# A change to a kernel

A Trainium2 kernel in raw Bass. Each change is traced through the code before it is run; then its result is given, and at the end why.

## The inputs

From the reference program:

~~~python
kernel_name = 'mk_xattn_ffn_d1_seqx_r4_c7e211'
~~~

The reference program's inputs, by name, type and shape:

~~~text
x: float32 [4, 512, 1024]
ctx_4096: float32 [4, 64, 1024]
L0_xattn_Wq: float32 [1536, 1024]
L0_xattn_Wk: float32 [384, 1024]
L0_xattn_Wv: float32 [384, 1024]
L0_xattn_Wo: float32 [1024, 1536]
L0_ffn_w_gate: float32 [2752, 1024]
L0_ffn_w_up: float32 [2752, 1024]
L0_ffn_w_down: float32 [1024, 2752]
~~~

## The kernel

This version passes the check below. Parts that the changes do not touch are left out, as marked.

~~~python
from contextlib import ExitStack
import concourse.bass as bass
from concourse import mybir
ALU = mybir.AluOpType
ACT = mybir.ActivationFunctionType
F32 = mybir.dt.float32
F16 = mybir.dt.float16
BF16 = mybir.dt.bfloat16
AX = mybir.AxisListType
P = 128
B = 4
T = 512
C = 64
S = T + C
D = 1024
KD = D // P
HD = 96
KV = 4
G = 4
H = KV * G
TT = T // P
ST = TT + 1
# ... lines 23 to 28 stand in the diff
I = 2752
QI = I // B
GU = 11
GU_LAST = 2 * QI - (GU - 1) * P
DN = 2
IC = -(-I // P)
# ... lines 35 to 37 left out
MAGIC = 1.5 * 2.0 ** 23
TILES = B * TT
# ... lines 40 to 46 stand in the diff
HEADS = (0, 1, 3, 2)
CUT = 11 * P
HALF = QC * D // 2
# ... lines 50 to 76 left out
def step_order(j, b):
    work = [("PV", j - 2, t) for t in range(ST)] if j >= 2 else []
    work += [("X", u, i) for u in side_work(j, b) for i in range(parts(u))]
    total, done, order, k = sum(cost(o) for o in work), 0, [], 0
# ... lines 81 to 91 left out
    return PRO if b is None else [o[1] for o in batch_order(b) if o[0] == "X" and o[2] == 0]
# ... lines 93 to 99 left out
OUT_USES = [(b, kv, h) for b in range(B) for kv in range(KV) for h in range(2)]
# ... lines 101 to 116 left out
def filled_at(b, u):
    return END[b, ("X", u, parts(u) - 1)]
NG_UNITS = B * NUNIT
def halves_of(u):
    return 1 if u < GU else 2
# ... lines 122 to 132 left out
def staged_items():
    items = sorted(weight_units() + split_items())
    return [(0.0, i) for i in (("wv", 0), ("wv", 1), ("q", 0, 1), ("q", 0, 2))] + items
STAGE = staged_items()
ITEM = {i: n for n, (_, i) in enumerate(STAGE)}
# ... lines 138 to 193 stand in the diff
    pool = []
    for b in range(B):
        for o in batch_order(b):
            t = END[b, o]
# ... lines 198 to 216 stand in the diff
                    dve.append((t + 0.1, "add", b, u))
                else:
                    act.append((t + 0.1, "evac", b, u))
                    dve.append((t + 1.6, "evac", b, u))
# ... lines 221 to 230 left out
    sp += [(1.0, "move_q", None, 0), (END[0, ("X", LATE_KEYS[-1], 1)] + 4.0, "move_k", None)]
    sp += [(filled_at(B - 1, VALUES[-1]) + 1.0, "first_gates")]
    for n, use in enumerate(QUERY_USES):
        if direct(use):
# ... lines 235 to 241 stand in the diff
    return b, ("WO", kv, TT - 1, h)
ACT_ORDER, DVE_ORDER, POOL_ORDER, SP_ORDER = engine_events()
def splits_before(n, slot):
    return sum(1 for i, use in enumerate(QUERY_USES[:n]) if not direct(use) and i % 2 == slot)
def loads_before(use):
    n = QUERY[use]
    return sum(1 for i, u in enumerate(QUERY_USES[:n]) if direct(u) and i % 2 == n % 2)
# ... lines 249 to 254 left out
class Kept:
    def __init__(self, nc, ctx):
        def sb(name, shape, dt):
            return ctx.enter_context(nc.sbuf_tensor(name, shape, dt))
        self.ident = sb("ident", [P, P], F32)
        self.minus_half = sb("minus_half", [P, TT], F32)
        self.s_w = sb("s_w", [P, B * NUNIT], F32)
# ... lines 262 to 268 stand in the diff
        def sem(name):
            return ctx.enter_context(nc.semaphore(name))
# ... lines 271 to 277 left out
        stats = sb("stats", [P, 2, 6], F32)
# ... lines 279 to 288 left out
        p_f = sb("p_f", [P, NF, S], F32)
        p_nat = sb("p_nat", [P, NN, 2 * S], F16)
        pT = sb("pT", [P, 2, PB, T], F16)
        early = pT[:].rearrange("p j m t -> p (j m t)").bitcast(F32)
        early_wk, early_wq = early[:, 0:3072], early[:, 3072:3072 + D]
# ... lines 294 to 307 stand in the diff
        ps_o = psum("ps_o", [P, 512], F32)
# ... lines 309 to 313 left out
        w_in_s = [sem(f"w_in_s{i}") for i in range(2)]
# ... lines 315 to 320 stand in the diff
        w_turned = sem("w_turned")
# ... lines 322 to 332 left out
        g_done = sem("g_done")
# ... lines 334 to 339 stand in the diff
        ev_hi = sem("ev_hi")
# ... lines 341 to 343 left out
        ctx_hi = sem("ctx_hi")
# ... lines 345 to 354 stand in the diff
        acc_done = sem("acc_done")
# ... lines 356 to 358 left out
        def filled(eng, use):
            eng.wait_ge(g_done, AT[use] + 1)
        def evacuated(eng, use):
            kind = use[1][0]
            if kind == "WO":
                eng.wait_ge(acc_done, ADDED[use] + 1)
            elif kind == "V":
                eng.wait_ge(v_done, VALUE[use] + 1)
            else:
                eng.wait_ge(ev_lo, SPLIT[use] + 1)
# ... lines 369 to 372 left out
        def halves(b, t):
# ... lines 374 to 376 left out
        def head(b, j):
            return b * H + j
        def tile(b, j, t):
            return head(b, j) * TT + t
        def group_of(j):
            return j // G, HEADS[j % G]
        def out_rows(j):
            kv, g = group_of(j)
            if g == G - 1:
                return o3[0:HD, 0, :], o3[0:HD, 1, :]
            return o2[0:HD, kv % 2, 0, g, :], o2[0:HD, kv % 2, 1, g, :]
        def scores(t):
# ... lines 389 to 394 stand in the diff
                cols = slice(a[0] * HALF, (a[0] + 1) * HALF)
                return wv_hi[:, cols], wv_lo[:, cols]
            if kind == "q":
                slot = (a[0] * QC + a[1]) % 2
                return wq2[:, slot, 0, :], wq2[:, slot, 1, :]
            return wo2[:, a[1], 0, :], wo2[:, a[1], 1, :]
        def split_from(n):
            return w_in[:, n % 2, 0:split_to(n)[0].shape[-1]]
# ... lines 403 to 410 left out
        def turn_blocks(k):
            g, h = TURNS[k]
            wide = g % NUNIT >= GU
            return (0, CUT // P) if wide else ((k % 2) * D, KD)
        def queries_ready(eng, b, kv, g):
            src = None if b == 0 and kv == 0 else (b - 1 if kv == 0 else b)
            if g == G - 1:
                eng.wait_ge(q_moved, (head(b, 0) // G + kv + 1) * QC * EV)
            else:
                evacuated(eng, (src, ("Q", kv, g)))
        @block.sync
# ... lines 422 to 428 stand in the diff
                    rows, cols = unit_shape(u)
                    src = (w_gu[q * 2 * QI + u * P:q * 2 * QI + u * P + rows, :] if u < GU
                           else w_dn[q * DN * P + (u - GU) * P:q * DN * P + (u - GU + 1) * P, :])
                elif kind == "wv":
                    rows, cols, src = P, HALF, wvT[:, a[0] * HALF:(a[0] + 1) * HALF]
                elif kind == "q":
                    rows, cols, src = P, D, wqT[a[0], :, a[1] * D:(a[1] + 1) * D]
                else:
                    rows, cols, src = P, HALF, woT[a[0], :, a[1] * HALF:(a[1] + 1) * HALF]
# ... lines 438 to 444 stand in the diff
                else:
                    sp.dma_start(wo_c[a[0], a[1]], wo2[:, a[1], :, :]).then_inc(wo_kept[a[1]], EV)
            def cache_first():
                sp.wait_ge(e_out, 1)
                sp.dma_start(wq_c[0, 0], wq2[:, 0, :, :]).then_inc(wq_kept[0], EV)
            def query_w(n):
# ... lines 451 to 453 left out
                sp.dma_start(wq2[:, slot, :, :], wq_c[kv, c]).then_inc(wq_in[slot], EV)
            def out_w(n):
                _, kv, h = OUT_USES[n]
                filled(sp, out_done(n - 2))
                sp.wait_ge(wo_kept[h], KV * EV)
                sp.dma_start(wo2[:, h, :, :], wo_c[kv, h]).then_inc(wo_in[h], EV)
# ... lines 460 to 466 stand in the diff
                    sp.wait_ge(w_stored[(k + 1) % 2], stores_before(k, (k + 1) % 2) * EV)
# ... lines 468 to 471 left out
            def keep(k):
# ... lines 473 to 479 left out
            def tokens(b, t):
# ... lines 481 to 486 left out
            def turn_tokens(b, t):
# ... lines 488 to 491 left out
                sp.dma_start_transpose(xnT[:, :, t * P:(t + 1) * P], halves(b, t)).then_inc(xn_turned[t], EV)
            def context(b):
                if b is not None:
                    sp.wait_ge(x_lo_s, tile_no(b, 2) + 1)
                sp.dma_start(ctx_in, ctxT[0 if b is None else b + 1]).then_inc(ctx_in_s, EV)
            def residual(b):
                sp.wait_ge(x2_out, b * 2 * EV)
                sp.wait_ge(x_lo_s, TT)
                sp.dma_start(x_acc[:], x[b * T:(b + 1) * T, :].rearrange("(t p) d -> p t d", p=P)).then_inc(acc_in, EV)
            def turn_p(b, j, t):
                if t == 0 and head(b, j) >= 2:
                    sp.wait_ge(pv_done, head(b, j) - 1)
# ... lines 504 to 518 stand in the diff
                    sp.dma_start(q2[32 * c:32 * c + 32, kv % 2, :, G - 1, :], q2[HD:P, kv % 2, :, c, :]).then_inc(
                        q_moved, EV)
            def move_k(b):
                evacuated(sp, keys_use(0 if b is None else b + 1, QC - 1))
                for c in range(QC):
                    sp.dma_start(k2[32 * c:32 * c + 32, :, G - 1, :], k2[HD:P, :, c, :]).then_inc(k_moved, EV)
            def move_o(b, kv):
                sp.wait_ge(o_lo_s, head(b, kv * G + HEADS.index(G - 1)) + 1)
                for c in range(QC):
                    sp.dma_start(o2[HD:P, kv % 2, :, c, :], o3[32 * c:32 * c + 32, :, :]).then_inc(o_moved, EV)
            def store_x(b, h):
                sp.wait_ge(acc_done, ADDED[b, ("WO", KV - 1, TT - 1, h)] + 1)
                c = slice(h * 512, (h + 1) * 512)
                sp.dma_start(x2[b * T:(b + 1) * T, c].rearrange("(t p) d -> p t d", p=P), x_acc[:, :, c]).then_inc(
                    x2_out, EV)
            def first_gates():
# ... lines 535 to 539 left out
                sp.dma_start(w_first[:, 0:GU * D].rearrange("p (u c) -> p u c", u=GU),
# ... lines 541 to 547 stand in the diff
            stage(0)
            tokens(None, 1)
# ... lines 550 to 552 left out
            sp.dma_start(early_wq, wqT[0, :, 0:D]).then_inc(e_in[0], EV)
            sp.dma_start(early_wk, wkT).then_inc(e_in[1], EV)
# ... lines 555 to 563 left out
            for i in range(2):
                sp.wait_ge(w_stored[i], stores_before(len(TURNS), i) * EV)
# ... lines 566 to 569 left out
        def _(pool):
# ... lines 571 to 575 left out
            def power(b, t):
# ... lines 577 to 579 left out
            def tokens_lo(b, t):
                pool.wait_ge(x_hi_s, tile_no(b, t) + 1)
                nc.gpsimd.tensor_tensor(halves(b, t)[:, D:2 * D], token_tile(b, t), halves(b, t)[:, 0:D],
                                        ALU.subtract).then_inc(x_lo_s, 1)
            def context_lo(b):
                n = 1 if b is None else b + 2
                pool.wait_ge(ctx_hi, n)
# ... lines 587 to 601 stand in the diff
                tokens_lo(None, t)
            for _, what, *a in POOL_ORDER:
                run[what](*a)
        @block.tensor
        def _(pe):
# ... lines 607 to 631 left out
            def v_proj(use, part, n):
                b, (_, s) = use
                if b is None:
                    if part == 0 and s < TT:
# ... lines 636 to 642 stand in the diff
                o = bank(use)[0:rows, 0:KV * HD]
                t = slice(s * P, s * P + rows)
                ws = [(c, slice(c * KV * HD, (c + 1) * KV * HD)) for c in chunks(part, n)]
                three(o, [(xnT_hi[:, c, t], xnT_lo[:, c, t], wv_hi[:, w], wv_lo[:, w]) for c, w in ws],
                      part == 0, part == n - 1)
            def q_proj(use, part, n):
                b, (_, kv, q) = use
                slot = (kv * QC + q) % 2
                if part == 0:
                    if direct(use):
                        pe.wait_ge(wq_in[slot], loads_before(use) * EV + EV)
# ... lines 654 to 660 stand in the diff
                    claim(use)
                o = bank(use)
                ws = [(c, slice(c * P, (c + 1) * P)) for c in chunks(part, n)]
                three(o[:], [(wq2[:, slot, 0, w], wq2[:, slot, 1, w], xnT_hi[:, c, 0:T], xnT_lo[:, c, 0:T]) for c, w in ws],
                      part == 0, part == n - 1)
            def out_proj(use, part, n):
                b, (_, kv, t, h) = use
                if t == 0 and h == 0:
                    pe.wait_ge(o_lo_s, head(b, (kv + 1) * G))
                    pe.wait_ge(o_moved, (b * KV + kv + 1) * QC * EV)
                if t == 0:
# ... lines 672 to 678 stand in the diff
                three(bank(use)[:], [(o2[:, kv % 2, 0, c, ts], o2[:, kv % 2, 1, c, ts], wo2[:, h, 0, w], wo2[:, h, 1, w])
                                     for c, w in enumerate(ws)], True, True)
            def score_tile(b, j, t):
                kv, g = group_of(j)
                if t == 0:
                    queries_ready(pe, b, kv, g)
                    if kv == G - 1:
                        pe.wait_ge(k_moved, (b + 1) * QC * EV)
                    elif j % G == 0:
                        evacuated(pe, keys_use(b, kv))
                if tile(b, j, t) >= 2:
                    pe.wait_ge(p_done, tile(b, j, t) - 1)
# ... lines 691 to 697 left out
            def pv_tile(b, j, t):
                kv = j // G
                if t == 0:
# ... lines 701 to 707 stand in the diff
                p = pT[:, j % 2, :, :]
# ... lines 709 to 712 left out
                else:
                    mm.then_inc(pv_done, 1)
# ... lines 715 to 720 left out
            for b in range(B):
                for kind, *a in batch_order(b):
# ... lines 723 to 726 left out
                    else:
                        u, part = a
                        unit[u[0]]((b, u), part, parts(u))
        @block.scalar
        def _(act):
            DOWN = 1.0 / W_UP
            def w_split(n):
# ... lines 734 to 739 left out
                    act.wait_ge(wq_kept[i % 2], splits_before(i, i % 2) * EV)
# ... lines 741 to 747 stand in the diff
                nc.scalar.activation(hi, src, ACT.Copy, scale=W_UP).then_inc(e_up, 1)
            def lift(g, h):
                n = ITEM["w", g]
# ... lines 751 to 753 left out
                nc.scalar.activation(w, w, ACT.Copy, bias=MAGIC, scale=w_inv[0:rows, :]).then_inc(w_up, 1)
            def evac(b, u):
                use = (b, u)
                filled(act, use)
                if u[0] == "Q":
                    nc.scalar.activation(q2[:, u[1] % 2, 0, u[2], :], bank(use)[:], ACT.Copy,
                                         scale=DOWN * SCALE).then_inc(ev_hi, 1)
                elif u[0] == "K":
                    _, c, h, *_ = u
                    nc.scalar.activation(k2[:, 0, c, h * (S // 2):(h + 1) * (S // 2)], bank(use)[:, 0:S // 2], ACT.Copy,
                                         scale=DOWN).then_inc(ev_hi, 1)
                else:
# ... lines 766 to 768 left out
                    ins = nc.scalar.activation(v_hi[0:rows, s, :, :], src, ACT.Copy)
                    if s == TT:
                        ins = nc.scalar.activation(v_hi[rows:2 * rows, s, :, :], src, ACT.Copy)
# ... lines 772 to 798 stand in the diff
                    act.wait_ge(xn_turned[(t - 2) % TT], b * EV + (2 * EV if t >= 2 else EV))
                nc.scalar.activation(halves(b, t)[:, 0:D], token_tile(b, t), ACT.Copy).then_inc(x_hi_s, 1)
            def context_hi(b):
                act.wait_ge(ctx_in_s, EV if b is None else (b + 2) * EV)
# ... lines 803 to 809 stand in the diff
            w_split(0)
            tokens_hi(None, 0)
            w_split(1)
# ... lines 813 to 825 left out
            for _, what, *a in ACT_ORDER:
                run[what](*a)
        @block.vector
        def _(dve):
# ... lines 830 to 837 stand in the diff
                nc.vector.scalar_tensor_tensor(lo, src, W_UP, hi, ALU.mult, ALU.subtract).then_inc(e_out, 1)
            def norm_stats(b, t):
                first = tile_no(b, t) * 4
                dve.wait_ge(x_in[t], EV if b is None else b * EV + 2 * EV)
                for h in range(2):
                    nc.vector.bn_stats(stats[:, h, :], token_tile(b, t)[:, h * 512:(h + 1) * 512]).then_inc(ln_st, 1)
                dve.wait_ge(ln_st, first + 2)
                dve.nop(nofuse=True)
                nc.vector.bn_aggr(mean_var[:, t, :], stats[:]).then_inc(ln_st, 1)
                dve.wait_ge(ln_st, first + 3)
                nc.vector.tensor_scalar(var_eps[:, t:t + 1], mean_var[:, t, 1:2], EPS, None, ALU.add).then_inc(ln_st, 1)
            def norm_tokens(b, t):
                dve.wait_ge(ln_pow, tile_no(b, t) + 1)
                nc.vector.tensor_scalar(token_tile(b, t), token_tile(b, t), mean_var[:, t, 0:1], rstd[:, t:t + 1],
                                        ALU.subtract, ALU.mult).then_inc(ln_y, 1)
            def evac(b, u):
                use = (b, u)
                if u[0] == "V":
# ... lines 856 to 858 left out
                    nc.vector.tensor_tensor(v_lo[0:rows, s, :, :],
                                            bank(use)[0:rows, 0:KV * HD].rearrange("p (k d) -> p k d", k=KV),
                                            v_hi[0:rows, s, :, :], ALU.subtract).then_inc(v_done, 1)
                    return
                dve.wait_ge(ev_hi, SPLIT[use] + 1)
                if u[0] == "Q":
                    _, kv, q = u
                    nc.vector.scalar_tensor_tensor(q2[:, kv % 2, 1, q, :], bank(use)[:], DOWN * SCALE,
                                                   q2[:, kv % 2, 0, q, :], ALU.mult, ALU.subtract).then_inc(ev_lo, 1)
                else:
                    _, c, h, *_ = u
                    s = slice(h * (S // 2), (h + 1) * (S // 2))
                    nc.vector.scalar_tensor_tensor(k2[:, 1, c, s], bank(use)[:, 0:S // 2], DOWN, k2[:, 0, c, s],
                                                   ALU.mult, ALU.subtract).then_inc(ev_lo, 1)
            def row_max(b, j, t):
# ... lines 874 to 893 stand in the diff
                halves = halves_of(g % NUNIT)
                s = s_w[0:rows, g:g + 1]
# ... lines 896 to 902 stand in the diff
                    return
                dve.wait_ge(w_small, smalls(g, halves))
                if halves == 2:
# ... lines 906 to 908 left out
                nc.vector.tensor_scalar(s, w_amax[0:rows, 0:1], 1.0 / QMAX, S_MIN, ALU.mult, ALU.max).then_inc(w_small, 1)
                dve.wait_ge(w_small, smalls(g + 1, -1))
                nc.vector.reciprocal(w_inv[0:rows, :], s).then_inc(w_small, 1)
# ... lines 912 to 918 stand in the diff
            def add_out(b, u):
                use = (b, u)
                _, kv, t, h = u
# ... lines 922 to 926 left out
                xs = x_acc[:, t, h * 512:(h + 1) * 512]
# ... lines 928 to 934 stand in the diff
            nc.vector.memset(s_w[:], 1.0)
            norm_stats(None, 0)
            w_split(0)
# ... lines 938 to 957 left out
def ffn_phase(nc, x2, gu_q, dn_q, kept, out):
# ... lines 959 to 962 left out
    with ExitStack() as ctx:
        def sb(name, shape, dt):
            return ctx.enter_context(nc.sbuf_tensor(name, shape, dt))
        def sem(name):
            return ctx.enter_context(nc.semaphore(name))
# ... lines 968 to 972 left out
        w_gu = sb("w_gu_sb", [P, (B - 1) * GU, KD, P], BF16)
        w_dn = sb("w_dn_sb", [P, B * DN, IC, P], BF16)
# ... lines 975 to 985 left out
        stats = sb("stats2", [P, 2, 6], F32)
# ... lines 987 to 1035 left out
        def _(sp):
# ... lines 1037 to 1089 left out
        def _(pool):
            def power(t):
# ... lines 1092 to 1098 left out
        def _(pe):
# ... lines 1100 to 1143 left out
        def _(act):
# ... lines 1145 to 1173 left out
        def _(dve):
# ... lines 1175 to 1245 left out
            def h_part(t, turned=None):
# ... lines 1247 to 1250 left out
                nc.vector.tensor_scalar(h_max[:], h_max[:], sx[:], 1.0 / QMAX, ALU.mult, ALU.mult).then_inc(h_small, 1)
# ... lines 1252 to 1254 left out
                nc.vector.reciprocal(h_inv[:], sh_next[:]).then_inc(h_small, 1)
                dve.wait_ge(h_small, s + 16)
                nc.vector.tensor_scalar(h_mul[:], h_inv[:], sx[:], None, ALU.mult).then_inc(h_small, 1)
                dve.wait_ge(h_small, s + 17)
                nc.vector.tensor_scalar(h_sb[:], h_sb[:], h_mul[:], MAGIC, ALU.mult, ALU.add).then_inc(h_small, 1)
                dve.wait_ge(h_small, s + 18)
                if turned is not None:
                    dve.wait_ge(h_turned, turned)
                nc.vector.tensor_scalar(h_int[:, 0:I], h_sb[:], MAGIC, None, ALU.subtract).then_inc(h_q, 1)
# ... lines 1264 to 1267 left out
            def result(t):
                dve.wait_ge(sh_set, t + 1)
                for h in range(2):
                    c = slice(h * 512, (h + 1) * 512)
                    dve.wait_ge(d_done, t * 2 + (h + 1))
                    nc.vector.scalar_tensor_tensor(u_sb[:, h, :], ps_d[h][:], sh[:], s_dn[:, c], ALU.mult,
                                                   ALU.mult).then_inc(d_read, 1)
# ... lines 1275 to 1277 left out
                    nc.vector.tensor_tensor(x_res[:, c], u_sb[:, h, :], x_res[:, c], ALU.add).then_inc(r_done, 1)
# ... lines 1279 to 1304 left out
def kernel_program(nc, x, ctxT, wqT, wkT, wvT, woT, w_gu, w_dn, out):
# ... lines 1306 to 1317 stand in the diff
    import concourse.bacc as _bacc
# ... lines 1319 to 1335 left out
    part = lambda w, q, a, e: w[q * QI + a:q * QI + e]
# ... lines 1337 to 1345 left out
~~~

## The check

Each version is built for the chip and then run in the instruction-level simulator with its race detector on. The run must end, and the outputs must be finite and agree with the reference within bounds. A version can fail by a data race, a semaphore race, a deadlock, NaN or inf, wrong values, a read of memory that it has not written, or a refusal by the build. The simulator fills memory that was never written with NaN and refuses most reads of bytes that still belong to an earlier tile. The race detector takes semaphore waits and drains, with what follows from them, as order. Queue order serves between TensorE's matmuls and transposes, except in the row-tile case below; on another engine it does not order a compute instruction's write after an earlier compute instruction's read, whatever the distance. It also counts as data races, when nothing orders them, two engines on one PSUM bank and 32-partition quadrant, reads included; two matmuls from different row tiles of one tiling mode into one bank and quadrant; and two Pool instructions in which different Q7 cores both read or both write the same 16 partitions, the cores being counted from each operand's start partition. A wait on an engine's compute instruction covers its earlier compute instructions. Most reads of SBUF or PSUM bytes last written under another tensor's name are refused, padding included.

## Change 1, to the kernel above

~~~diff
--- before.py
+++ after.py
@@ -23,6 +23,7 @@
 QC = 3
 EPS = 1e-5
 W_UP = 2.0 ** 6
+P_UP = 2.0 ** 9
 SCALE = float(HD) ** -0.5
 NG = 3
 EV = 16
@@ -40,7 +41,7 @@
 NUNIT = GU + DN
 def unit_shape(n):
     return (P if n < GU - 1 else GU_LAST, D) if n < GU else (P, I)
-NF = 2
+NF = 4
 NN = 4
 PB = 9
 STEPS = H + 2
@@ -138,56 +139,67 @@
 FIRST = 4
 def item_halves(i):
     return halves_of(i[1] % NUNIT) if i[0] == "w" else 1
-def ups(i, half=0):
-    return sum(item_halves(k) for _, k in STAGE[:ITEM[i]]) + half + 1
-def freed(n):
-    return ups(STAGE[n][1], item_halves(STAGE[n][1]) - 1)
+def lifts(g, half=0):
+    return sum(halves_of(i % NUNIT) for i in range(g)) + half + 1
+def split_no(n):
+    return sum(1 for _, i in STAGE[:n + 1] if i[0] != "w")
 def smalls(g, k):
     return sum(2 * halves_of(i % NUNIT) + 1 for i in range(g)) + k
 TURNS = [(g, h) for g in range(NG_UNITS) for h in range(halves_of(g % NUNIT))]
 def stores_before(k, parity):
     return (k - parity + 1) // 2
+LAND = 6.0
+TOKEN_LEAD, TOKEN_STEP = 15.0, 9.0
 def stage_events():
     act, dve, sp = [], [], []
-    done = {}
+    done, split, lifted, turned, kept = {0: 0.0, 1: 0.0, 2: 0.0, 3: 0.0}, 0.0, 0.0, [0.0], [0.0, 0.0]
     for n, (t, i) in enumerate(STAGE):
         if n < FIRST:
-            done[n] = 0.0
             continue
         load = max(done[n - 2] + 1.0, t - 24.0)
         sp.append((load, "stage", n))
-        t = max(t, load + 5.0)
-        if i[0] == "w":
-            g = i[1]
-            if item_halves(i) == 1:
-                dve += [(t, "scale", g, 0), (t + 6.0, "round", g, 0)]
-                act.append((t + 3.0, "lift", g, 0))
-                sp += [(t + 8.0, "turn", TURNS.index((g, 0))), (t + 12.0, "keep", TURNS.index((g, 0)))]
-                done[n] = t + 6.5
-            else:
-                k = TURNS.index((g, 0))
-                dve += [(t, "scale", g, 0), (t + 3.0, "scale", g, 1), (t + 9.0, "round", g, 0), (t + 15.0, "round", g, 1)]
-                act += [(t + 6.0, "lift", g, 0), (t + 9.0, "lift", g, 1)]
-                sp += [(t + 10.5, "turn", k), (t + 15.0, "keep", k), (t + 16.5, "turn", k + 1), (t + 21.0, "keep", k + 1)]
-                done[n] = t + 15.5
-        else:
+        t = max(t, load + LAND + 1.0)
+        if i[0] != "w":
+            t = split = max(t, split + 3.0)
             act.append((t, "split", n))
             dve.append((t + 2.5, "split", n))
-            sp.append((t + 4.5, "cache", n))
-            done[n] = t + 4.0
+            sp.append((t + 6.0, "cache", n))
+            done[n] = t + 5.0
+            continue
+        g, halves = i[1], item_halves(i)
+        t = max(t, lifted + 1.5)
+        for h in range(halves):
+            dve.append((t, "scale", g, h))
+            t += 3.0
+        for h in range(halves):
+            act.append((t, "lift", g, h))
+            t += 3.0
+        lifted = t
+        t -= 3.0 * (halves - 1)
+        for h in range(halves):
+            k = TURNS.index((g, h))
+            t = max(t, turned[-1] + LAND)
+            dve.append((t, "round", g, h))
+            wide = halves == 2 or (k and halves_of(TURNS[k - 1][0] % NUNIT) == 2)
+            t = max(t + 2.5, (kept[-1] if wide else kept[-2]) + LAND)
+            sp += [(t, "turn", k), (t + LAND, "keep", k)]
+            turned.append(t)
+            kept.append(t + LAND)
+        done[n] = t
     return act, dve, sp
 def token_events(b):
-    q = filled_at(b, ("Q", KV - 1, QC - 1)) - 12.0
+    q = filled_at(b, ("Q", KV - 1, QC - 1)) - TOKEN_LEAD
     act, dve, pool, sp = [], [], [], []
     for t in range(TT):
-        s = q + 8.0 * t
-        sp += [(s - 7.0, "tokens", b, t), (s + 11.0, "turn_tokens", b, t)]
-        dve += [(s, "stats", b, t), (s + 4.0, "norm", b, t)]
-        pool += [(s + 2.5, "power", b, t), (s + 8.0, "tokens_lo", b, t)]
-        act.append((s + 5.5, "tokens_hi", b, t))
-    sp.append((q + 25.0, "context", b))
-    act.append((q + 31.0, "context_hi", b))
-    pool.append((q + 32.5, "context_lo", b))
+        s = q + TOKEN_STEP * t
+        sp += [(s - 8.0, "tokens", b, t), (s + 16.0, "turn_tokens", b, t)]
+        dve += [(s, "stats", b, t), (s + 8.0, "norm", b, t)]
+        pool += [(s + 2.5, "power", b, t), (s + 12.0, "tokens_lo", b, t)]
+        act.append((s + 9.5, "tokens_hi", b, t))
+    s = q + TOKEN_STEP * 2 + 16.0
+    sp.append((s, "context", b))
+    act.append((s + 8.0, "context_hi", b))
+    pool.append((s + 9.5, "context_lo", b))
     return act, dve, pool, sp
 def engine_events():
     act, dve, sp = stage_events()
@@ -198,19 +210,16 @@
             if o[0] == "S":
                 j, k = o[1:]
                 dve.append((t + 0.1, "max", b, j, k))
-                act.append((t + 1.0, "exp", b, j, k))
-                pool.append((t + 3.0, "low", b, j, k))
-                sp.append((t + 5.0, "turn_p", b, j, k))
-                if k == TT - 1:
-                    dve.append((t + 3.3, "invert", b, j))
-                    sp += [(t + 3.8, "inv_out", b, j), (t + 6.5, "inv_in", b, j)]
+                dve.append((t + 2.0, "invert", b, j, k))
+                act += [(t + 1.0, "exp", b, j, k), (t + 2.4, "high", b, j, k)]
+                pool.append((t + 3.1, "low", b, j, k))
+                sp.append((t + 6.0, "turn_p", b, j, k))
             elif o[0] == "PV" and o[2] == TT:
                 j = o[1]
-                dve.append((t + 0.1, "normalise", b, j))
-                act.append((t + 1.4, "out_hi", b, j))
-                pool.append((t + 2.2, "out_lo", b, j))
+                act.append((t + 0.1, "out_hi", b, j))
+                dve.append((t + 0.9, "out_lo", b, j))
                 if HEADS[j % G] == G - 1:
-                    sp.append((t + 4.0, "move_o", b, j // G))
+                    sp.append((t + 2.5, "move_o", b, j // G))
             elif o[0] == "X" and o[2] == parts(o[1]) - 1:
                 u = o[1]
                 if u[0] == "WO":
@@ -235,7 +244,7 @@
             sp.append((filled_at(*QUERY_USES[n - 2]) + 0.3, "query_w", n))
     for n, (b, kv, h) in enumerate(OUT_USES):
         if b:
-            sp.append((filled_at(*out_done(n - 2)) + 0.3, "out_w", n))
+            sp.append((filled_at(*out_done(n - 2)) + 1.5, "out_w", n))
     return [sorted(e, key=lambda x: x[0]) for e in (act, dve, pool, sp)]
 def out_done(n):
     b, kv, h = OUT_USES[n]
@@ -262,7 +271,7 @@
         self.w_first = sb("w_first", [P, 4 * QC * D], BF16)
         self.w_first_in = ctx.enter_context(nc.semaphore("w_first_in"))
         self.x2_out = ctx.enter_context(nc.semaphore("x2_out"))
-def attention_phase(nc, x, ctxT, wqT, wkT, wvT, woT, w_gu, w_dn, x2, inv_d, wq_c, wo_c, gu_q, dn_q, kept):
+def attention_phase(nc, x, ctxT, wqT, wkT, wvT, woT, w_gu, w_dn, x2, wq_c, wo_c, gu_q, dn_q, kept):
     with ExitStack() as ctx:
         def sb(name, shape, dt):
             return ctx.enter_context(nc.sbuf_tensor(name, shape, dt))
@@ -294,14 +303,12 @@
         ctx_in = xc[:, 0, 0:KD * C].rearrange("p (k c) -> p k c", k=KD)
         o2 = sb("o2", [P, 2, 2, QC, T], F16)
         o3 = sb("o3", [P, 2, T], F16)
-        o_tmp = sb("o_tmp", [P, T], F32)
-        inv_sum = sb("inv_sum", [P, 2, T], F32)
         w_int = sb("w_int", [P, CUT], BF16)
         w_t = sb("w_t", [P, 2 * D], BF16)
         small = sb("small", [P, 48], F32)
         mean_var = small[:, 0:8].rearrange("p (t c) -> p t c", t=TT)
         var_eps, rstd = small[:, 8:12], small[:, 12:16]
-        sums, inv_col, neg_max = [small[:, a:a + 8].rearrange("p (j t) -> p j t", j=2) for a in (16, 24, 32)]
+        sums, inv_sum, neg_max = [small[:, a:a + 8].rearrange("p (j t) -> p j t", j=2) for a in (16, 24, 32)]
         w_amax, w_inv = small[:, 40:42], small[:, 42:43]
         ps_g = [psum(f"ps_g{i}", [P, 512], F32) for i in range(NG)]
         ps_s = [psum(f"ps_s{i}", [P, 1024], F32) for i in range(2)]
@@ -315,6 +322,8 @@
         e_in = [sem(f"e_in{i}") for i in range(2)]
         e_up = sem("e_up")
         e_out = sem("e_out")
+        h_up = sem("h_up")
+        h_out = sem("h_out")
         w_up = sem("w_up")
         w_out = sem("w_out")
         w_small = sem("w_small")
@@ -334,6 +343,8 @@
         s_done = sem("s_done")
         mx_done = sem("mx_done")
         p_done = sem("p_done")
+        p_high = sem("p_high")
+        p_scaled = sem("p_scaled")
         p_low = sem("p_low")
         p_turned = [sem(f"p_turned{t}") for t in range(TT)]
         pv_done = sem("pv_done")
@@ -345,10 +356,8 @@
         ctx_lo = sem("ctx_lo")
         v_up = sem("v_up")
         v_done = sem("v_done")
+        sum_down = sem("sum_down")
         inv_done = sem("inv_done")
-        inv_out_s = sem("inv_out_s")
-        inv_in_s = [sem(f"inv_in_s{i}") for i in range(2)]
-        o_mul = sem("o_mul")
         o_hi_s = sem("o_hi_s")
         o_lo_s = sem("o_lo_s")
         o_moved = sem("o_moved")
@@ -389,6 +398,12 @@
             return ps_s[t % 2][:, 0:S]
         def staged(eng, n):
             eng.wait_ge(w_in_s[n % 2], (n // 2 + 1) * EV)
+        def freed(eng, n):
+            kind, *a = STAGE[n][1]
+            if kind == "w":
+                eng.wait_ge(w_out, lifts(a[0], halves_of(a[0] % NUNIT) - 1))
+            else:
+                eng.wait_ge(h_out, split_no(n))
         def split_to(n):
             kind, *a = STAGE[n][1]
             if kind == "wv":
@@ -422,7 +437,7 @@
         def _(sp):
             def stage(n):
                 if n >= 2:
-                    sp.wait_ge(w_out, freed(n - 2))
+                    freed(sp, n - 2)
                 kind, *a = STAGE[n][1]
                 if kind == "w":
                     q, u = divmod(a[0], NUNIT)
@@ -438,7 +453,7 @@
                 sp.dma_start(w_in[0:rows, n % 2, 0:cols], src).then_inc(w_in_s[n % 2], EV)
             def cache(n):
                 kind, *a = STAGE[n][1]
-                sp.wait_ge(w_out, freed(n))
+                freed(sp, n)
                 if kind == "q":
                     slot = (a[0] * QC + a[1]) % 2
                     sp.dma_start(wq_c[a[0], a[1]], wq2[:, slot, :, :]).then_inc(wq_kept[slot], EV)
@@ -460,7 +475,7 @@
             def turn(k):
                 g, h = TURNS[k]
                 rows, _ = unit_part(g, h)
-                sp.wait_ge(w_out, ups(("w", g), h))
+                sp.wait_ge(w_out, lifts(g, h))
                 first, blocks = turn_blocks(k)
                 sp.wait_ge(w_stored[k % 2], stores_before(k, k % 2) * EV)
                 if blocks > KD or (k and turn_blocks(k - 1)[1] > KD):
@@ -504,15 +519,6 @@
                 sp.wait_ge(p_low, tile(b, j, t) + 1)
                 sp.nop(nofuse=True)
                 sp.dma_start_transpose(pT[:, j % 2, :, t * P:(t + 1) * P], p_nat[:, t % NN, :]).then_inc(p_turned[t], EV)
-            def inv_out(b, j):
-                sp.wait_ge(inv_done, head(b, j) + 1)
-                sp.dma_start(inv_d[j], inv_col[:, j % 2, :]).then_inc(inv_out_s, EV)
-            def inv_in(b, j):
-                sp.wait_ge(inv_out_s, (head(b, j) + 1) * EV)
-                if head(b, j) >= 2:
-                    sp.wait_ge(o_mul, head(b, j) - 1)
-                sp.dma_start(inv_sum[0:HD, j % 2, :], inv_d[j].rearrange("p t -> (p t)").partition_broadcast(HD)).then_inc(
-                    inv_in_s[j % 2], EV)
             def move_q(b, kv):
                 evacuated(sp, (b, ("Q", kv, QC - 1)))
                 for c in range(QC):
@@ -541,7 +547,7 @@
                              gu_q[0:GU].rearrange("u p c -> p u c")).then_inc(w_first_in, EV)
             run = {"stage": stage, "cache": cache, "query_w": query_w, "out_w": out_w, "turn": turn, "keep": keep,
                    "tokens": tokens, "turn_tokens": turn_tokens, "context": context, "residual": residual,
-                   "turn_p": turn_p, "inv_out": inv_out, "inv_in": inv_in, "move_q": move_q, "move_k": move_k,
+                   "turn_p": turn_p, "move_q": move_q, "move_k": move_k,
                    "move_o": move_o, "store_x": store_x, "first_gates": first_gates}
             tokens(None, 0)
             context(None)
@@ -587,15 +593,13 @@
                 nc.gpsimd.tensor_tensor(xnT_lo[:, :, T:S], ctx_in, xnT_hi[:, :, T:S], ALU.subtract).then_inc(
                     ctx_lo, 1)
             def chances_lo(b, j, t):
-                f, n = p_f[:, t % NF, :], p_nat[:, t % NN, :]
-                pool.wait_ge(p_done, tile(b, j, t) + 1)
-                nc.gpsimd.tensor_tensor(n[:, S + C:2 * S], f[:, 0:T], n[:, 0:T], ALU.subtract)
-                nc.gpsimd.tensor_tensor(n[:, S:S + C], f[:, T:S], n[:, T:S], ALU.subtract).then_inc(p_low, 1)
-            def out_lo(b, j):
-                hi, lo = out_rows(j)
-                pool.wait_ge(o_hi_s, head(b, j) + 1)
-                nc.gpsimd.tensor_tensor(lo, o_tmp[0:HD, :], hi, ALU.subtract).then_inc(o_lo_s, 1)
-            run = {"power": power, "tokens_lo": tokens_lo, "context_lo": context_lo, "low": chances_lo, "out_lo": out_lo}
+                f, h = p_f[:, t % NF, :], p_nat[:, t % NN, :]
+                pool.wait_ge(p_high, tile(b, j, t) + 1)
+                nc.gpsimd.tensor_tensor(f, f, inv_sum[:, j % 2, t:t + 1].broadcast_to([P, S]), ALU.mult).then_inc(p_scaled, 1)
+                pool.wait_ge(p_scaled, tile(b, j, t) + 1)
+                nc.gpsimd.tensor_tensor(h[:, S + C:2 * S], f[:, 0:T], h[:, 0:T], ALU.subtract)
+                nc.gpsimd.tensor_tensor(h[:, S:S + C], f[:, T:S], h[:, T:S], ALU.subtract).then_inc(p_low, 1)
+            run = {"power": power, "tokens_lo": tokens_lo, "context_lo": context_lo, "low": chances_lo}
             context_lo(None)
             for t in range(TT):
                 power(None, t)
@@ -636,7 +640,7 @@
                         pe.wait_ge(xn_turned[s], EV)
                     elif s == ST - 1:
                         pe.wait_ge(ctx_lo, 1)
-                        pe.wait_ge(w_out, freed(ITEM["wv", part]))
+                        freed(pe, ITEM["wv", part])
                 if part == 0:
                     claim(use)
                 rows = P if s < TT else C
@@ -654,7 +658,7 @@
                     elif kv == 0 and q == 0:
                         pe.wait_ge(e_out, 1)
                     else:
-                        pe.wait_ge(w_out, freed(ITEM["q", kv, q]))
+                        freed(pe, ITEM["q", kv, q])
                     if kv == 0 and q == 0:
                         for t in range(TT):
                             pe.wait_ge(xn_turned[t], EV if b is None else b * EV + 2 * EV)
@@ -672,7 +676,7 @@
                     if b:
                         pe.wait_ge(wo_in[h], ((b - 1) * KV + kv + 1) * EV)
                     else:
-                        pe.wait_ge(w_out, freed(ITEM["o", kv, h]))
+                        freed(pe, ITEM["o", kv, h])
                 claim(use)
                 ts = slice(t * P, (t + 1) * P)
                 ws = [slice(c * 512, (c + 1) * 512) for c in range(QC)]
@@ -701,7 +705,7 @@
                     if j == 0:
                         evacuated(pe, values_use(b))
                     if head(b, j):
-                        pe.wait_ge(o_mul, head(b, j))
+                        pe.wait_ge(o_lo_s, head(b, j))
                     for i in range(TT):
                         pe.wait_ge(p_turned[i], (head(b, j) + 1) * EV)
                 o = ps_o[0:HD, :]
@@ -741,7 +745,7 @@
                 elif kind == "o" and a[0]:
                     filled(act, out_done(a[0] * 2 + a[1] - 2))
                     act.wait_ge(wo_kept[a[1]], a[0] * EV)
-                nc.scalar.activation(split_to(n)[0], split_from(n), ACT.Copy, scale=W_UP).then_inc(w_up, 1)
+                nc.scalar.activation(split_to(n)[0], split_from(n), ACT.Copy, scale=W_UP).then_inc(h_up, 1)
             def early_split(i):
                 act.wait_ge(e_in[i], EV)
                 hi, src = ((wq2[:, 0, 0, :], early_wq), (wk_hi, early_wk))[i]
@@ -772,27 +776,28 @@
                     ins.then_inc(v_up, 1)
             def chances(b, j, t):
                 n = tile(b, j, t)
-                bias = neg_max[:, j % 2, t:t + 1]
                 act.wait_ge(mx_done, n + 1)
                 if n >= NF:
                     act.wait_ge(p_low, n - NF + 1)
-                if t == 0 and head(b, j) >= 2:
-                    act.wait_ge(inv_done, head(b, j) - 1)
-                nc.scalar.activation(p_f[:, t % NF, :], scores(t), ACT.Exp, bias=bias, accum_out=sums[:, j % 2, t:t + 1])
+                nc.scalar.activation(p_f[:, t % NF, :], scores(t), ACT.Exp, bias=neg_max[:, j % 2, t:t + 1],
+                                     accum_out=sums[:, j % 2, t:t + 1]).then_inc(p_done, 1)
+            def chances_hi(b, j, t):
+                act.wait_ge(inv_done, tile(b, j, t) + 1)
                 if head(b, j):
                     act.wait_ge(p_turned[t], head(b, j) * EV)
                 elif t < TT:
                     for i in (2, 3):
                         act.wait_ge(xn_turned[i], EV)
-                nc.scalar.activation(p_nat[:, t % NN, 0:S], scores(t), ACT.Exp, bias=bias).then_inc(p_done, 1)
+                nc.scalar.activation(p_nat[:, t % NN, 0:S], p_f[:, t % NF, :], ACT.Copy,
+                                     scale=inv_sum[:, j % 2, t:t + 1]).then_inc(p_high, 1)
             def out_hi(b, j):
                 kv, g = group_of(j)
-                act.wait_ge(o_mul, head(b, j) + 1)
+                act.wait_ge(pv_done, head(b, j) + 1)
                 if j % G == 0 and kv >= 2:
                     filled(act, (b, ("WO", kv - 2, TT - 1, 1)))
                 if g == G - 1 and head(b, j) >= G:
                     act.wait_ge(o_moved, (head(b, j) // G) * QC * EV)
-                nc.scalar.activation(out_rows(j)[0], o_tmp[0:HD, :], ACT.Copy).then_inc(o_hi_s, 1)
+                nc.scalar.activation(out_rows(j)[0], ps_o[0:HD, :], ACT.Copy, scale=1.0 / P_UP).then_inc(o_hi_s, 1)
             def tokens_hi(b, t):
                 act.wait_ge(ln_y, tile_no(b, t) + 1)
                 if b is not None:
@@ -803,7 +808,7 @@
                 if b is not None:
                     filled(act, values_use(b))
                 nc.scalar.activation(xnT_hi[:, :, T:S], ctx_in, ACT.Copy).then_inc(ctx_hi, 1)
-            run = {"split": w_split, "lift": lift, "evac": evac, "exp": chances, "out_hi": out_hi,
+            run = {"split": w_split, "lift": lift, "evac": evac, "exp": chances, "high": chances_hi, "out_hi": out_hi,
                    "tokens_hi": tokens_hi, "context_hi": context_hi}
             act.wait_ge(dconsts, 3)
             context_hi(None)
@@ -830,8 +835,8 @@
             DOWN = 1.0 / W_UP
             def w_split(n):
                 hi, lo = split_to(n)
-                dve.wait_ge(w_up, ups(STAGE[n][1]))
-                nc.vector.scalar_tensor_tensor(lo, split_from(n), W_UP, hi, ALU.mult, ALU.subtract).then_inc(w_out, 1)
+                dve.wait_ge(h_up, split_no(n))
+                nc.vector.scalar_tensor_tensor(lo, split_from(n), W_UP, hi, ALU.mult, ALU.subtract).then_inc(h_out, 1)
             def early_split(i):
                 dve.wait_ge(e_up, i + 1)
                 hi, lo, src = ((wq2[:, 0, 0, :], wq2[:, 0, 1, :], early_wq), (wk_hi, wk_lo, early_wk))[i]
@@ -874,20 +879,17 @@
                 dve.wait_ge(s_done, tile(b, j, t) + 1)
                 nc.vector.tensor_reduce(neg_max[:, j % 2, t:t + 1], scores(t), AX.X, ALU.max,
                                         negate=True).then_inc(mx_done, 1)
-            def invert(b, j):
-                dve.wait_ge(p_done, tile(b, j, TT - 1) + 1)
-                if head(b, j) >= 2:
-                    dve.wait_ge(inv_out_s, (head(b, j) - 1) * EV)
-                nc.vector.reciprocal(inv_col[:, j % 2, :], sums[:, j % 2, :]).then_inc(inv_done, 1)
-            def by_tile(a):
-                return a.rearrange("p (t q) -> p t q", t=TT)
-            def normalise(b, j):
-                dve.wait_ge(pv_done, head(b, j) + 1)
-                dve.wait_ge(inv_in_s[j % 2], (head(b, j) // 2 + 1) * EV)
-                if head(b, j):
-                    dve.wait_ge(o_lo_s, head(b, j))
-                inv = inv_sum[0:HD, j % 2, :].rearrange("p (q t) -> p t q", t=TT)
-                nc.vector.tensor_tensor(by_tile(o_tmp[0:HD, :]), by_tile(ps_o[0:HD, :]), inv, ALU.mult).then_inc(o_mul, 1)
+            def invert(b, j, t):
+                dve.wait_ge(p_done, tile(b, j, t) + 1)
+                s = sums[:, j % 2, t:t + 1]
+                nc.vector.tensor_scalar(s, s, 1.0 / P_UP, None, ALU.mult).then_inc(sum_down, 1)
+                dve.wait_ge(sum_down, tile(b, j, t) + 1)
+                nc.vector.reciprocal(inv_sum[:, j % 2, t:t + 1], s).then_inc(inv_done, 1)
+            def out_lo(b, j):
+                hi, lo = out_rows(j)
+                dve.wait_ge(o_hi_s, head(b, j) + 1)
+                nc.vector.scalar_tensor_tensor(lo, ps_o[0:HD, :], 1.0 / P_UP, hi, ALU.mult, ALU.subtract).then_inc(
+                    o_lo_s, 1)
             def tile_scale(g, h):
                 n = ITEM["w", g]
                 rows, cols = unit_part(g, h)
@@ -896,7 +898,7 @@
                 if h == 0:
                     staged(dve, n)
                     if g:
-                        dve.wait_ge(w_up, ups(("w", g - 1), halves_of((g - 1) % NUNIT) - 1))
+                        dve.wait_ge(w_up, lifts(g) - 1)
                 nc.vector.tensor_reduce(w_amax[0:rows, h:h + 1], w_in[0:rows, n % 2, cols], AX.X, ALU.max,
                                         apply_absolute_value=True).then_inc(w_small, 1)
                 if h < halves - 1:
@@ -912,7 +914,7 @@
             def round_off(g, h):
                 n, k = ITEM["w", g], TURNS.index((g, h))
                 rows, cols = unit_part(g, h)
-                dve.wait_ge(w_up, ups(("w", g), h))
+                dve.wait_ge(w_up, lifts(g, h))
                 dve.wait_ge(w_turned, k * EV)
                 nc.vector.tensor_scalar(w_int[0:rows, 0:cols.stop - cols.start], w_in[0:rows, n % 2, cols], MAGIC, None,
                                         ALU.subtract).then_inc(w_out, 1)
@@ -928,7 +930,7 @@
                 nc.vector.scalar_tensor_tensor(xs, bank(use)[:], 1.0 / (W_UP * W_UP), xs, ALU.mult,
                                                ALU.add).then_inc(acc_done, 1)
             run = {"split": w_split, "stats": norm_stats, "norm": norm_tokens, "evac": evac, "max": row_max,
-                   "invert": invert, "normalise": normalise, "scale": tile_scale, "round": round_off, "add": add_out}
+                   "invert": invert, "out_lo": out_lo, "scale": tile_scale, "round": round_off, "add": add_out}
             nc.vector.memset(v_lo[C:P, TT, :, :], 0.0).then_inc(dconsts, 1)
             nc.vector.memset(w_int[:].bitcast(F32), 0.0).then_inc(dconsts, 1)
             nc.vector.memset(w_t[:].bitcast(F32), 0.0).then_inc(dconsts, 1)
@@ -1306,12 +1308,11 @@
     x2 = nc.dram_tensor("x2", [B * T, D], F32).ap()
     gu_q = nc.dram_tensor("gu_q", [B * GU, P, KD * P], BF16).ap()
     dn_q = nc.dram_tensor("dn_q", [B * DN, P, IC * P], BF16).ap()
-    inv_d = nc.dram_tensor("inv_d", [H, P, TT], F32).ap()
     wq_c = nc.dram_tensor("wq_c", [KV, QC, P, 2, D], F16).ap()
     wo_c = nc.dram_tensor("wo_c", [KV, 2, P, 2, HALF], F16).ap()
     with ExitStack() as ctx:
         kept = Kept(nc, ctx)
-        attention_phase(nc, x, ctxT, wqT, wkT, wvT, woT, w_gu, w_dn, x2, inv_d, wq_c, wo_c, gu_q, dn_q, kept)
+        attention_phase(nc, x, ctxT, wqT, wkT, wvT, woT, w_gu, w_dn, x2, wq_c, wo_c, gu_q, dn_q, kept)
         ffn_phase(nc, x2, gu_q, dn_q, kept, out)
 def kernel(**inputs):
     import numpy as _np
~~~

### Trace

1. Hunks, in order.
   - `P_UP = 2.0 ** 9`. `NF` goes from 2 to 4 (`p_f`).
   - `ups`/`freed(n)` give way to `lifts` and `split_no`. `stage_events` and `token_events` get new times.
   - Attention events: `invert` per tile, new `high`, `inv_out`/`inv_in`/`normalise` gone, `out_lo` moves from Pool to DVE. `out_w` comes 1.2 later.
   - `inv_d`, `o_tmp` and the old `inv_sum` go; `inv_col`'s columns 24..31 of `small` become `inv_sum`.
   - Semaphores `h_up`, `h_out`, `p_high`, `p_scaled`, `sum_down` are added; `inv_out_s`, two `inv_in_s` and `o_mul` are removed.
   - `freed(eng, n)` is used in `stage`, `cache`, `v_proj`, `q_proj`, `out_proj`; `turn` uses `lifts`.
   - Pool `chances_lo` scales `p_f` in place. PE `pv_tile` waits on `o_lo_s`.
   - ACT: one `exp`, then `chances_hi`; `out_hi` reads `ps_o`. DVE: `invert`, `out_lo`, new counts.

2. Space and semaphores. `p_f` grows from 4608 to 9216 bytes per partition. `o_tmp` (2048) and the old `inv_sum` (2*512*4 = 4096) leave, so the net is 1536 bytes less. Semaphores: five in, four out. Nothing grows enough to matter.

3. Do the split counters match their increments? `lift` increments `w_up` and `round_off` increments `w_out`, once per half. For g=0, `lifts(0,0)` = 1. For g=11 (the first wide unit), `lifts(11,0)` = 12 and `lifts(11,1)` = 13. `tile_scale` for g waits `lifts(g) - 1`, all lifts of earlier units. `split` increments `h_up` on ACT and `h_out` on DVE once each; `split_no(0)` = 1 and `split_no(3)` = 4, since the first four items are splits. Each counter needs its own events in order: splits have `t = split = max(t, split + 3.0)`, lifts start past `lifted + 1.5`, and rounds follow `turned[-1] + LAND`. All are monotone.

4. Does dropping the common count expose `w_in`? `stage(n)` calls `freed(sp, n - 2)`, the previous holder of that slot. For a weight, `w_out` means the round has read it. For a split, `h_out` follows `h_up`, so both reads are over. A split could now be staged ahead of a weight of the other parity, but `w_in_s[n % 2]` is per parity and n follows n-2 by `done[n - 2] + 1.0`. No wait can be met by the wrong transfer.

5. Stage timing. A narrow unit has scale t, lift t+3, round at t+6 or later, turn at least 2.5 after. A wide unit has scales t, t+3, lifts t+6, t+9, first round at t+9 or later, after its lift. `keep` is at turn+6, and the next turn at least at turn+8.5, or turn+12 when wide. A same-slot query split two splits on falls after t+6, where `cache` sits; that cache waits only on the DVE split at t+2.5, so there is no cycle.

6. First tile, n=0. `max` gives `mx_done`=1; `exp` writes `p_f[0]` and `sums[:,0,0]`, `p_done`=1. `invert` waits `p_done` 1, scales `sums` in place, waits `sum_down` 1, then writes `inv_sum`, `inv_done`=1. `chances_hi` waits `inv_done` 1, which carries `p_done`, so its read of ACT's own `p_f` is ordered. Pool waits `p_high` 1 before overwriting `f`, then waits `p_scaled` 1 before reading it. All inputs are written under their own names.

7. Tile reuse, n=4 (head 1, t=0). `exp` writes `p_f[0]` after `p_low` >= 1, and Pool's last subtraction of tile 0 follows `p_high`, so ACT's read is covered too. `p_nat[0]` is rewritten after `p_turned[0]` >= 16. The last tile, n=255, waits `p_low` >= 252, the same distance of four.

8. The old wait on `inv_done` for `sums` is gone. Does n=8 overwrite `sums[:,0,0]` too early? ACT has already passed `chances_hi` for n=0, which waited `inv_done` 1, raised by the reciprocal after reading `sums`. The question closes there. For `inv_sum[:,0,0]` at n=8, DVE waits `p_done` 9; that `exp` waited `p_low` 5, so Pool has finished tile 0 and ACT's read lies before it. `neg_max` closes by DVE's earlier wait on `p_done` 1 in `invert`.

9. Score banks. `chances_hi` reads `p_f`, not `scores(t)`. PE writes tile n after `p_done` >= n-1, so the exponential of n-2 is done, and that followed `mx_done`. DVE, ACT and PE do not meet in a bank.

10. `ps_o`. `out_hi` waits `pv_done` head+1, `out_lo` waits `o_hi_s` head+1, and the next PV waits `o_lo_s` = head. The Trainium skill's PSUM page counts even two reading engines on one bank and quadrant as a collision; here the ACT read is over before the DVE read starts. All 64 heads follow the same chain.

11. `o2`/`o3` lifetimes. For kv>=2, ACT waits for the earlier `WO` before writing; DVE follows through `o_hi_s`. `o3` waits `o_moved`, and `move_o` waits `o_lo_s`, which now means DVE wrote lo after ACT's hi. At a batch change, `pv_done` covers PE's earlier projections, provided `batch_order` keeps them in their batch; those lines are left out.

12. Operands. Pool's tensors are all in SBUF, with a step-0 `[P, S]` view of a `[P, 1]` value; all start at partition 0, so cores keep their own partitions. `out_lo` has one PSUM input, as VectorE permits. `chances_hi` takes a per-partition scale, as `lift` does with Copy.

13. Values. `sums`/512 inverted gives 512/sum, so normalised chances are at most 512, within fp16. PV is 512 times the result and both `out_hi` and `out_lo` multiply by 1/512. `W_UP` factors are untouched. The sum is taken along each query row, and each row is now scaled before transposition, so no broadcast to output columns is needed.

14. Deadlock through queues. `high` at END(n)+2.4 waits for `invert` at +2.0, which waits for `exp` at +1.0; `low` is at +3.1, `turn_p` at +6.0. `high` for n needs `turn_p` for n-4, safe if four tiles take more than 3.6. Three score products of 576 columns are about 0.7 µs a tile, and PV adds several µs per head, so that holds. `turn_p(j,0)` waits PV of j-2, which `step_order` puts first in the work of step j.

15. Token times. `tokens(b,2)` is at q+10, while `tokens_lo(b,0)` is at q+12; if `tokens` waits on it (its lines are left out), SP stalls. Pool work before q+12 has END(n) <= q+8.9, and needs `turn_p` of n-4 at or before q+14.9 minus four tiles; with a step over about 5 µs that precedes q+10, so no cycle. `context` at q+34 follows `tokens_lo(b,2)` at q+30. Context values now arrive later (f+28.5 against f+20.5, f the last Q fill); the order of late units is left out, so this remains a residual risk.

16. Weighing. No data race, count error or illegal operand follows from the printed lines. The riskiest new access is Pool's in-place rewrite of `p_f`, closed by `pool.wait_ge(p_high, tile(b, j, t) + 1)` before and `act.wait_ge(p_low, n - NF + 1)` after. What remains is a possible stall from the new event times. The forecast is a pass.

Verdict before the run: it passes the check (chance of passing: 77 in 100).

### Result

The version passed the check.

## Why change 1 passed

A near version failed with a data race:

~~~text
RaceCondition: Single-core race (core 0)
READ(w_int) without proper synchronization with prior op WRITE(w_int) which is DVE instruction #89, but this READ is only synchronized with DVE instructions through #86. The current op is SDMA packets on HWDGE queue of SP (qSPDynamicHW) engines 0,1,2,3,4,5,6,7,8,9,10,11,12,13,14,15 (#42 on engine 0).
[cut]
~~~

From that version to this one (the hunks that bear on the fault; 12 others are left out):

~~~diff
--- before.py
+++ after.py
@@ -140,8 +140,8 @@
 def item_halves(i):
     return halves_of(i[1] % NUNIT) if i[0] == "w" else 1
-def ups(i, half=0):
-    return sum(item_halves(k) for _, k in STAGE[:ITEM[i]]) + half + 1
-def freed(n):
-    return ups(STAGE[n][1], item_halves(STAGE[n][1]) - 1)
+def lifts(g, half=0):
+    return sum(halves_of(i % NUNIT) for i in range(g)) + half + 1
+def split_no(n):
+    return sum(1 for _, i in STAGE[:n + 1] if i[0] != "w")
 def smalls(g, k):
     return sum(2 * halves_of(i % NUNIT) + 1 for i in range(g)) + k
@@ -467,5 +476,5 @@
                 g, h = TURNS[k]
                 rows, _ = unit_part(g, h)
-                sp.wait_ge(w_out, ups(("w", g), h))
+                sp.wait_ge(w_out, lifts(g, h))
                 first, blocks = turn_blocks(k)
                 sp.wait_ge(w_stored[k % 2], stores_before(k, k % 2) * EV)
@@ -827,6 +836,6 @@
             def w_split(n):
                 hi, lo = split_to(n)
-                dve.wait_ge(w_up, ups(STAGE[n][1]))
-                nc.vector.scalar_tensor_tensor(lo, split_from(n), W_UP, hi, ALU.mult, ALU.subtract).then_inc(w_out, 1)
+                dve.wait_ge(h_up, split_no(n))
+                nc.vector.scalar_tensor_tensor(lo, split_from(n), W_UP, hi, ALU.mult, ALU.subtract).then_inc(h_out, 1)
             def early_split(i):
                 dve.wait_ge(e_up, i + 1)
@@ -906,5 +915,5 @@
                 n, k = ITEM["w", g], TURNS.index((g, h))
                 rows, cols = unit_part(g, h)
-                dve.wait_ge(w_up, ups(("w", g), h))
+                dve.wait_ge(w_up, lifts(g, h))
                 dve.wait_ge(w_turned, k * EV)
                 nc.vector.tensor_scalar(w_int[0:rows, 0:cols.stop - cols.start], w_in[0:rows, n % 2, cols], MAGIC, None,
~~~

The easiest place to break was the wait before the DMA that reads `w_int`. New `stage_events` delays a round with `t = max(t, turned[-1] + LAND)` while splits take their own times, so a later split's DVE work can precede an earlier weight's `round_off`.

In the near version both incremented `w_out`, and `ups` counted in `STAGE` order. The split's increment could therefore satisfy `sp.wait_ge(w_out, ups(("w", g), h))` before that round ran.

The message fits: an SP-queue DMA reads `w_int` written by DVE #89 but is synchronized only through #86. The reader is likely `turn` (its DMA lines are left out) and the writer `round_off`; the message names neither function.

This version sends splits to `h_up`/`h_out`. `w_out` then counts rounds alone, in order, so `sp.wait_ge(w_out, lifts(g, h))` is met only by the intended round. Rule, from code and message: a count proves a particular producer only if no increment that it leaves out can land in that producer's place; here that takes increments in the counted order.

The kernel before the change shared the counter too, but put rounds at fixed offsets (`t + 6.0`, `t + 9.0`, `t + 15.0`) from each item; likely the item spacing kept stage order, though that spacing is left out.

On a chip. No chip run of this version is shown, and a pass in the simulator leaves that open.

The trace in hindsight. Step 3 decided it: each counter has one kind of event, in monotone order. It did not name the mixed `w_out` count that the near version met.

Step 14 is false in "PV adds several µs per head, so that holds": `work` gets PV only `if j >= 2`. From a tile of j = 0 to the same tile of j = 1, four tiles at its 0.7 µs make 2.8, under 3.6; only side work, whose placement is left out, can fill the gap.

Steps 11, 14 and 15 rested on left-out lines: `batch_order`, costs, the body of `tokens`. The simulator pass settles their ordering and stall doubts for this build only.

To carry over. When new event times let one kind of work overtake another, check whether both raise one semaphore whose wait values are counted in the old list order; a count per kind, in its own order, closes it.
